# A change to a kernel

A Trainium2 kernel in raw Bass. Each change is traced through the code before it is run; then its result is given, and at the end why.

## The inputs

From the reference program:

~~~python
kernel_name = 'mk_seq_postln_d1_jaxref_r8_9f6494'
_drawn_inputs = setup_inputs
def setup_inputs(seed: int=0):
    np.random.seed(seed)
    _w = jnp.asarray
    def _L0_attn_setup():
        import jax, jax.numpy as jnp
        import numpy as np
        import math
        DIM = 128
        NUM_HEADS = 16
        HEAD_DIM = DIM // NUM_HEADS
        BATCH = 4
        SEQ = 512
        def _feature_map(x, R):
            x = x / math.sqrt(HEAD_DIM)
            proj = jnp.einsum('bhnd,dm->bhnm', x, R)
            sq_norm = jnp.sum(x * x, axis=-1, keepdims=True)
            return jnp.exp(proj - 0.5 * sq_norm)
        key = jax.random.key(seed)
        ks = jax.random.split(key, 10)
        s = 1.0 / math.sqrt(DIM)
        return {'x': jax.random.normal(ks[0], (BATCH, SEQ, DIM), dtype=jnp.float32), 'Wq': jax.random.normal(ks[1], (DIM, DIM), dtype=jnp.float32) * s, 'bq': jax.random.normal(ks[2], (DIM,), dtype=jnp.float32) * 0.01, 'Wk': jax.random.normal(ks[3], (DIM, DIM), dtype=jnp.float32) * s, 'bk': jax.random.normal(ks[4], (DIM,), dtype=jnp.float32) * 0.01, 'Wv': jax.random.normal(ks[5], (DIM, DIM), dtype=jnp.float32) * s, 'bv': jax.random.normal(ks[6], (DIM,), dtype=jnp.float32) * 0.01, 'Wo': jax.random.normal(ks[7], (DIM, DIM), dtype=jnp.float32) * s, 'bo': jax.random.normal(ks[8], (DIM,), dtype=jnp.float32) * 0.01, 'R': jax.random.normal(ks[9], (HEAD_DIM, HEAD_DIM), dtype=jnp.float32) * 0.4}
    _L0_attn_in = _L0_attn_setup()
    def _L0_ffn_setup():
        import jax, jax.numpy as jnp
        import numpy as np
        E, H, I, K = (8, 128, 256, 2)
        B, S = (4, 256)
        key = jax.random.key(seed)
        k1, k2, k3, k4 = jax.random.split(key, 4)
        x = jax.random.normal(k1, (B, S, H), dtype=jnp.float32)
        router_w = jax.random.uniform(k2, (E, H), dtype=jnp.float32, minval=-1.0, maxval=1.0) / np.sqrt(H).astype(np.float32)
        w13 = jax.random.normal(k3, (E, H, 2 * I), dtype=jnp.float32) * 0.02
        w2 = jax.random.normal(k4, (E, I, H), dtype=jnp.float32) * 0.02
        return {'x': x, 'router_w': router_w, 'w13': w13, 'w2': w2}
    _L0_ffn_in = _L0_ffn_setup()
    _d = {'L0_attn_x': _L0_attn_in['x'], 'L0_attn_Wq': _L0_attn_in['Wq'], 'L0_attn_bq': _L0_attn_in['bq'], 'L0_attn_Wk': _L0_attn_in['Wk'], 'L0_attn_bk': _L0_attn_in['bk'], 'L0_attn_Wv': _L0_attn_in['Wv'], 'L0_attn_bv': _L0_attn_in['bv'], 'L0_attn_Wo': _L0_attn_in['Wo'], 'L0_attn_bo': _L0_attn_in['bo'], 'L0_attn_R': _L0_attn_in['R'], 'L0_ffn_router_w': _L0_ffn_in['router_w'], 'L0_ffn_w13': _L0_ffn_in['w13'], 'L0_ffn_w2': _L0_ffn_in['w2']}
    _x0 = _d['L0_attn_x']
    _d['L0_attn_x'] = jax.random.normal(jax.random.fold_in(jax.random.key(seed), 1), (32, 256, 128), dtype=_x0.dtype)
    del _x0
    return _d
def setup_inputs(seed=0):
    import zlib
    import numpy as np
    out = dict(_drawn_inputs(seed))
    spreads = {}
    factors = {'L0_attn_bq': 8.0,
     'L0_attn_bk': 8.0,
     'L0_attn_bo': 8.0,
     'L0_ffn_router_w': 8.0,
     'L0_ffn_w13': 8.0,
     'L0_ffn_w2': 8.0}
    for name, (base, spread) in spreads.items():
        noise = np.random.default_rng([zlib.crc32(name.encode()), seed]).standard_normal(out[name].shape)
        drawn = base * np.exp(spread * noise) if base else spread * noise
        out[name] = jnp.asarray(drawn.astype(out[name].dtype))
    for name, factor in factors.items():
        out[name] = (out[name] * factor).astype(out[name].dtype)
    return out
~~~

## The kernel

This version passes the check below. Parts that the changes do not touch are left out, as marked.

~~~python
from contextlib import ExitStack
import numpy as np
import concourse.bass as bass
from concourse import mybir
ALU = mybir.AluOpType
ACT = mybir.ActivationFunctionType
F32 = mybir.dt.float32
F32R = mybir.dt.float32r
BF16 = mybir.dt.bfloat16
U32 = mybir.dt.uint32
I32 = mybir.dt.int32
AX_X = mybir.AxisListType.X
P = 128
DIM = 128
HEADS = 16
HEAD_DIM = DIM // HEADS
BATCHES, SEQ = 32, 256
TOKENS = BATCHES * SEQ
EXPERTS = 8
INNER = 256
TOP_K = 2
LN_EPS = 1e-5
GT = 4
GROUPS = TOKENS // (GT * P)
TILES = TOKENS // P
HALVES = 2
HALF_GROUPS = GROUPS // HALVES
CONSTANTS = 10
PAYLOAD = 4
ROW = DIM + PAYLOAD
CHOICES = TOP_K * TOKENS
HALF_CHOICES = CHOICES // HALVES
UNROLL = 12
BLOCKS = -(-(HALF_CHOICES // P + EXPERTS - 1) // UNROLL) * UNROLL
REGION = TOKENS // HALVES + P
HALF_ROWS = EXPERTS * REGION + UNROLL * P
FILLS = HALVES * (EXPERTS + UNROLL)
TURNS = HALVES * BLOCKS // UNROLL
LEAD = 4
HALF_PAIRS = HALF_GROUPS // 2
QUADS = HALF_GROUPS // 4
FIRST_PAIRS = TURNS // 2 + 1
def moe_kernel(nc, x, weights_fold, weights_rest, w13, w2, out):
    with ExitStack() as ctx:
        def sb(name, shape, dt=F32):
            return ctx.enter_context(nc.sbuf_tensor(name, shape, dt))
        def bank(name, shape, dt=F32):
            return ctx.enter_context(nc.psum_tensor(name, shape, dt))
        def sem(name):
            return ctx.enter_context(nc.semaphore(name))
        sorted_rows = nc.dram_tensor("sorted_rows", [HALVES * HALF_ROWS, ROW], F32, kind="Internal").ap()
        expert_out = nc.dram_tensor("expert_out", [CHOICES + FILLS * P, DIM], F32, kind="Internal").ap()
        fold_s = sb("fold_s", [P, 3 * DIM + 2])
        r_s, wq_s, wk_s = (fold_s[:, n * DIM:(n + 1) * DIM] for n in range(3))
        bq_s, bk_s = fold_s[:, 3 * DIM:3 * DIM + 1], fold_s[:, 3 * DIM + 1:3 * DIM + 2]
        rest_s = sb("rest_s", [P, 6 * DIM + EXPERTS])
        wqT_s, wkT_s, wvT_s, woT_s, bv_s, bo_s = (rest_s[:, n * DIM:(n + 1) * DIM] for n in range(6))
        router_in = rest_s[:, 6 * DIM:6 * DIM + EXPERTS]
        router_s = sb("router_s", [P, EXPERTS])
        w13_s = sb("w13_s", [P, EXPERTS, 2 * INNER])
        w13_hi = sb("w13_hi", [P, EXPERTS, 2 * INNER], F32R)
        w13_lo = sb("w13_lo", [P, EXPERTS, 2 * INNER], F32R)
        w2_s = sb("w2_s", [P, EXPERTS, 2, DIM])
        ident = sb("ident", [P, P])
        head_mask = sb("head_mask", [P, HEADS, HEAD_DIM])
        neg_half_sum = sb("neg_half_sum", [P, P])
        blk_r = sb("blk_r", [P, P])
        wqrT, wkrT = sb("wqrT", [P, P]), sb("wkrT", [P, P])
        bqr, bkr = sb("bqr", [P, 1]), sb("bkr", [P, 1])
        before = sb("before", [P, P], BF16)
        ones_b = sb("ones_b", [P, P], BF16)
        bo_split = sb("bo_split", [P, GT, DIM], BF16)
        bo_rest = sb("bo_rest", [P, 2, DIM])
        iota_e = sb("iota_e", [P, EXPERTS], U32)
# ... lines 75 to 82 left out
        blk_f = sb("blk_f", [P, BLOCKS])
        blk_row_i = sb("blk_row_i", [P, HALVES, BLOCKS], I32)
        blk_row_f = sb("blk_row_f", [P, HALVES, BLOCKS])
        ones8 = sb("ones8", [P, EXPERTS])
        x_all = sb("x_all", [P, TILES, DIM])
        x_in = sb("x_in", [P, GT, DIM])
        xT = sb("xT", [P, GT * P])
        q_sq, k_sq = sb("q_sq", [P, GT * P]), sb("k_sq", [P, GT * P])
        q_feat, k_feat = sb("q_feat", [P, GT * P]), sb("k_feat", [P, GT * P])
        k_tok = sb("k_tok", [P, GT, DIM])
        v_tok = sb("v_tok", [P, GT, DIM])
        kv_den = sb("kv_den", [P, 2, DIM + HEADS])
        den = sb("den", [P, GT, HEADS])
# ... lines 96 to 149 left out
        B = [bank(f"bank{n}", [P, 512]) for n in range(8)]
        fold_in, rest_in, xg_in = sem("fold_in"), sem("rest_in"), sem("xg_in")
# ... lines 152 to 160 left out
        c_pool, c_dve, c_pe, c_act = sem("c_pool"), sem("c_dve"), sem("c_pe"), sem("c_act")
        pe_xT, pe_q, pe_k, pe_v, pe_fq, pe_fk = (sem(n) for n in ("pe_xT", "pe_q", "pe_k", "pe_v", "pe_fq", "pe_fk"))
        pe_kT, pe_kv, pe_att, pe_attT, pe_wo = (sem(n) for n in ("pe_kT", "pe_kv", "pe_att", "pe_attT", "pe_wo"))
        pe_x2T, pe_logit, pe_place = (sem(n) for n in ("pe_x2T", "pe_logit", "pe_place"))
        ac_xT, ac_q2, ac_k2, ac_fq, ac_fk, ac_kT = (sem(n) for n in ("ac_xT", "ac_q2", "ac_k2", "ac_fq", "ac_fk", "ac_kT"))
        ac_attT, ac_x2T, ac_rows, ac_exp8 = (sem(n) for n in ("ac_attT", "ac_x2T", "ac_rows", "ac_exp8"))
        dv_v, dv_kv, dv_den, dv_z, dv_att = (sem(n) for n in ("dv_v", "dv_kv", "dv_den", "dv_z", "dv_att"))
        dv_res, dv_stat, dv_mv, dv_eps, pl_rstd, dv_shift = (sem(n) for n in ("dv_res", "dv_stat", "dv_mv", "dv_eps", "pl_rstd", "dv_shift"))
        dv_top, dv_idx, dv_gap, dv_cho, dv_both = (sem(n) for n in ("dv_top", "dv_idx", "dv_gap", "dv_cho", "dv_both"))
        dv_sum, dv_wd, dv_wd2, dv_w1, dv_pay = (sem(n) for n in ("dv_sum", "dv_wd", "dv_wd2", "dv_w1", "dv_pay"))
        dv_place, dv_pick, dv_slot = (sem(n) for n in ("dv_place", "dv_pick", "dv_slot"))
        tb, fill_ready, table_ready = sem("tb"), sem("fill_ready"), sem("table_ready")
        d_xT, d_h, d_hT, d_y = (sem(n) for n in ("d_xT", "d_h", "d_hT", "d_y"))
# ... lines 174 to 176 left out
        def x_group(n):
            return x_all[:, n * GT:(n + 1) * GT, :].rearrange("p (h t) d -> p h t d", h=2)
        def live(g):
            return not isinstance(g, int) or 0 <= g < GROUPS
        def first(g):
            return isinstance(g, int) and g == 0
        def bc(ap, axis, shape):
            return ap.unsqueeze(axis).to_broadcast(shape)
        def constants_stand(eng):
            eng.wait_ge(c_dve, CONSTANTS)
        def known(eng, value):
            return value if isinstance(value, int) else eng.compute_val(value)
        def stage_a_turns(eng, turn):
            def straight(lo, hi, h):
                for i in range(lo, hi):
                    turn(i, h, i % 2)
            def pairs(lo, hi, h):
                with eng.Fori(lo, hi, 2) as i:
                    turn(i, h, lo % 2)
                    turn(i + 1, h, (lo + 1) % 2)
# ... lines 197 to 218 left out
            def load_groups(lo, hi):
                with sp.Fori(lo, hi) as n:
                    group = x_tok[bass.ds(n, 1)].rearrange("n p h t d -> (n p) h t d")
                    constants_stand(sp)
                    sp.wait_ge(pe_xT, n)
                    sp.dma_start(x_in_v, group).then_inc(xg_in, 16)
            def fill(h):
                sp.wait_ge(fill_ready, h + 1)
                for s in scattered:
                    sp.wait_ge(s, (h + 1) * (16 * HALF_CHOICES // P // 2))
                starts = nc.values_load_multi_w_load_instructions(
                    fill_at[0:1, h, :], (mybir.EngineType.SP,), min_val=0, max_val=HALVES * HALF_ROWS - P,
                    skip_runtime_bounds_check_because="a region has a block's rows to spare")[1]
                for e in range(EXPERTS):
                    sp.dma_start(sorted_rows[bass.ds(starts[e], P), :], fill_rows[:, h * EXPERTS + e, :]
                                 ).then_inc(filled[h], 16)
# ... lines 235 to 244 left out
            def load_pair(b, g, again):
                if again is not None:
                    read = known(sp, again)
                    constants_stand(sp)
                    sp.wait_ge(f_add, read)
                src = pair[g] if isinstance(g, int) else \
                    pair[bass.ds(g, 1)].rearrange("n p h e -> (n p) h e")
                sp.dma_start(pair_in[:, b, :, :, :].rearrange("p h a b -> p h (a b)"), src
                             ).then_inc(pair_loaded[b], 16)
# ... lines 254 to 323 left out
            def turn(i, h, par):
                c, d = i - 2, i - 3
                def scatter(t, k):
                    pool.indirect_dma_start(
                        out=sorted_rows[:, :],
                        out_offset=bass.IndirectOffsetOnAxis(
                            ap=slots[:, 1 - par, t, k:k + 1], axis=0),
                        in_=rows_now[:, 1 - par, t, :],
                        in_offset=None).then_inc(scattered[1 - par], 16)
                if live(c):
                    pool.wait_ge(dv_eps, c + 1)
                    nc.gpsimd.tensor_tensor(rstd[:, :], var_eps[:, :], minus_half[:, :], ALU.pow).then_inc(pl_rstd, 1)
                if live(d):
                    ready = known(pool, d + 1)
                    constants_stand(pool)
                    pool.wait_ge(dv_slot, ready)
                    pool.wait_ge(dv_pay, ready)
                    for t in range(GT):
                        scatter(t, 0)
                        scatter(t, 1)
            pool.wait_ge(c_dve, CONSTANTS)
            stage_a_turns(pool, turn)
            def inverse_std(b, g, again):
                if again is not None:
                    pool.wait_ge(f_fin, again)
                pool.wait_ge(f_eps, g + 1)
                nc.gpsimd.tensor_tensor(rstd2[:, b, :], var_eps2[:, b, :], minus_half[:, :],
                                        ALU.pow).then_inc(f_rstd, 1)
# ... lines 352 to 371 left out
            pool.wait_ge(f_fin, HALF_GROUPS)
            with pool.Fori(QUADS, 2 * QUADS) as q:
                for b in range(4):
                    inverse_std(b, 4 * q + b, 4 * q + b - 3)
        @block.scalar
        def _(act):
            act.wait_ge(c_pe, 2)
            nc.scalar.activation(wqrT[:, :], B[0][:, 0:P], ACT.Copy).then_inc(c_act, 1)
            nc.scalar.activation(wkrT[:, :], B[1][:, 0:P], ACT.Copy).then_inc(c_act, 1)
            nc.scalar.activation(bqr[:, :], B[0][:, P:P + 1], ACT.Copy).then_inc(c_act, 1)
            nc.scalar.activation(bkr[:, :], B[1][:, P:P + 1], ACT.Copy).then_inc(c_act, 1)
            act.wait_ge(rest_in, 16)
            nc.scalar.activation(router_s[:, :], router_in, ACT.Copy, scale=2.0).then_inc(c_act, 1)
            act.wait_ge(c_act, 5)
            def round_weights(experts):
                for e in experts:
                    nc.scalar.activation(w13_hi[:, e, :], w13_s[:, e, :], ACT.Copy, scale=2.0).then_inc(w13_h, 1)
            def turn(i, h, par):
                n, a, b, c = i + 1, i, i - 1, i - 2
                if live(a):
                    act.wait_ge(pe_q, a + 1)
                    nc.scalar.activation(q_sq[:, :], B[1][:, :], ACT.Square, bias=bq_s[:, :]).then_inc(ac_q2, 1)
                if live(b):
                    act.wait_ge(pe_kT, b + 1)
                    nc.scalar.activation(k_tok[:, :, :], B[3][:, :].rearrange("p (t d) -> p t d", t=GT),
                                         ACT.Copy).then_inc(ac_kT, 1)
                if live(a):
                    act.wait_ge(pe_k, a + 1)
                    nc.scalar.activation(k_sq[:, :], B[2][:, :], ACT.Square, bias=bk_s[:, :]).then_inc(ac_k2, 1)
                if live(c):
                    act.wait_ge(dv_shift, c + 1)
                    if not (isinstance(c, int) and c < 2):
                        act.wait_ge(scattered[par], (c - par) * (8 * TOP_K * GT))
                    for t in range(GT):
                        st = nc.scalar.activation(rows_now[:, par, t, 0:DIM], resid[:, t, :], ACT.Identity,
                                                  bias=shift[:, t:t + 1], scale=rstd[:, t:t + 1])
                    st.then_inc(ac_rows, 1)
                if live(a):
                    act.wait_ge(pe_fq, a + 1)
                    if not first(a):
                        act.wait_ge(pe_att, a)
                    nc.scalar.activation(q_feat[:, :], B[1][:, :], ACT.Exp, bias=bqr[:, :]).then_inc(ac_fq, 1)
                if live(c):
                    act.wait_ge(pe_x2T, c + 1)
                    nc.scalar.activation(x2T[:, :, :], B[6][:, :].rearrange("p (t d) -> p t d", t=GT),
                                         ACT.Copy).then_inc(ac_x2T, 1)
                if live(a):
                    act.wait_ge(pe_fk, a + 1)
                    nc.scalar.activation(k_feat[:, :], B[2][:, :], ACT.Exp, bias=bkr[:, :]).then_inc(ac_fk, 1)
                if live(b):
                    act.wait_ge(pe_attT, b + 1)
                    nc.scalar.activation(attnT[:, :, :], B[4][:, :].rearrange("p (t d) -> p t d", t=GT),
                                         ACT.Copy).then_inc(ac_attT, 1)
                if live(n):
                    act.wait_ge(pe_xT, n + 1)
                    nc.scalar.activation(xT[:, :], B[0][:, :], ACT.Copy).then_inc(ac_xT, 1)
                if live(c):
                    act.wait_ge(dv_gap, c + 1)
                    nc.scalar.activation(exp8[:, :, :], gap8[:, :, :], ACT.Exp).then_inc(ac_exp8, 1)
                if isinstance(i, int) and 0 <= i < 4:
                    act.wait_ge(w13_in, 16)
                    round_weights(range(i * EXPERTS // 4, (i + 1) * EXPERTS // 4))
            stage_a_turns(act, turn)
            def silu(j, u):
                act.wait_ge(d_h, j + 1)
                nc.scalar.activation(silu_g[:, u % 2, :], B[u % 2][:, 0:INNER], ACT.Silu).then_inc(d_silu, 1)
            def hidden_out(j, u):
                act.wait_ge(d_hT, j + 1)
                nc.scalar.activation(hiddenT[:, u % 2, :], B[2 + u % 2][:, 0:INNER], ACT.Copy).then_inc(d_hTc, 1)
            def round_x(j, u):
                act.wait_ge(d_xT, j + 1)
                nc.scalar.activation(blk_xT_hi[:, u % 2, :], B[4 + u % 2][:, 0:P], ACT.Copy).then_inc(d_xTh, 1)
# ... lines 444 to 485 left out
        def _(dve):
# ... lines 487 to 499 left out
            nc.vector.scalar_tensor_tensor(blk_r[:, :], r_s[:, :], float(HEAD_DIM) ** -0.5, hm,
                                           ALU.mult, ALU.mult).then_inc(c_dve, 1)
            dve.wait_ge(rest_in, 16)
            nc.vector.tensor_copy(bo_split[0:1, :, :], bc(bo_s[0:1, :], 1, [1, GT, DIM])).then_inc(c_dve, 1)
            dve.wait_ge(c_dve, 12)
            nc.vector.tensor_tensor(bo_rest[0:1, 0, :], bo_s[0:1, :], bo_split[0:1, 0, :],
                                    ALU.subtract).then_inc(c_dve, 1)
            dve.wait_ge(c_dve, 13)
            nc.vector.tensor_copy(bo_split[32:33, :, :], bc(bo_rest[0:1, 0, :], 1, [1, GT, DIM])).then_inc(c_dve, 1)
            dve.wait_ge(c_dve, 14)
            nc.vector.tensor_copy(bo_rest[32:33, 0, :], bo_rest[0:1, 0, :]).then_inc(c_dve, 1)
            dve.wait_ge(c_dve, 15)
            nc.vector.tensor_tensor(bo_rest[32:33, 1, :], bo_rest[32:33, 0, :], bo_split[32:33, 0, :],
                                    ALU.subtract).then_inc(c_dve, 1)
            dve.wait_ge(c_dve, 16)
            nc.vector.tensor_copy(bo_split[64:65, :, :], bc(bo_rest[32:33, 1, :], 1, [1, GT, DIM])).then_inc(c_dve, 1)
            grouped = [P, GT, HEADS, HEAD_DIM]
            def turn(i, h, par):
                a, b, c, d = i, i - 1, i - 2, i - 3
                if live(c):
                    dve.wait_ge(pe_wo, c + 1)
                    if isinstance(c, int) and c < 3:
                        dve.wait_ge(x_in_a, 16 * 3)
                    else:
                        dve.wait_ge(x_in_b, 16 * (GROUPS - 3))
                    nc.vector.tensor_tensor(resid[:, :, :], B[5][:, :].rearrange("p (t d) -> p t d", t=GT),
                                            x_all[:, bass.ds(c * GT, GT), :], ALU.add).then_inc(dv_res, 1)
# ... lines 527 to 553 left out
                            slots[:, 1 - par, :, :].rearrange("p t k -> p k t"),
                            picked[:, :, :, :], AX_X, ALU.add).then_inc(dv_slot, 1)
                if live(c):
                    dve.wait_ge(pl_rstd, c + 1)
                    nc.vector.scalar_tensor_tensor(shift[:, :], meanvar[:, :, 0], -1.0, rstd[:, :],
                                                   ALU.mult, ALU.mult).then_inc(dv_shift, 1)
                if live(b):
                    dve.wait_ge(pe_kv, b + 1)
                    nc.vector.tensor_tensor(
                        kv_den[:, :, 0:DIM], B[3][:, 0:2 * DIM].rearrange("p (a d) -> p a d", a=2),
                        bc(hm, 1, [P, 2, DIM]), ALU.mult).then_inc(dv_kv, 1)
                if live(a):
                    dve.wait_ge(pe_v, a + 1)
                    nc.vector.tensor_tensor(v_tok[:, :, :], B[0][:, :].rearrange("p (t d) -> p t d", t=GT),
                                            bc(bv_s[:, :], 1, [P, GT, DIM]), ALU.add).then_inc(dv_v, 1)
                if live(b):
                    dve.wait_ge(pe_att, b + 1)
                    att = [B[4 + m][:, 0:2 * (DIM + HEADS)].rearrange("p (t d) -> p t d", t=2) for m in range(2)]
                    for m in range(2):
                        st = nc.vector.tensor_scalar(den[:, 2 * m:2 * m + 2, :], att[m][:, :, DIM:DIM + HEADS],
                                                     1e-8, None, ALU.add)
                    st.then_inc(dv_den, 1)
                    dve.wait_ge(dv_den, b + 1)
                    nc.vector.reciprocal(zrec[:, :, :], den[:, :, :]).then_inc(dv_z, 1)
                    dve.wait_ge(dv_z, b + 1)
                    for m in range(2):
                        st = nc.vector.tensor_tensor(
                            attn[:, 2 * m:2 * m + 2, :].rearrange("p t (h e) -> p t h e", h=HEADS),
                            att[m][:, :, 0:DIM].rearrange("p t (h e) -> p t h e", h=HEADS),
                            bc(zrec[:, 2 * m:2 * m + 2, :], 3, [P, 2, HEADS, HEAD_DIM]), ALU.mult)
                    st.then_inc(dv_att, 1)
                if live(c):
                    constants_stand(dve)
                    dve.wait_ge(pe_logit, c + 1)
                    for t in range(GT):
                        st = nc.vector.max(top8[:, t, :], B[7][:, t * EXPERTS:(t + 1) * EXPERTS])
                    st.then_inc(dv_top, 1)
                    constants_stand(dve)
# ... lines 592 to 595 left out
                    nc.vector.tensor_tensor(gap8[:, :, :], top8[:, :, :], top8[:, :, 0:1].to_broadcast([P, GT, 8]),
                                            ALU.subtract).then_inc(dv_gap, 1)
                    dve.wait_ge(dv_idx, c + 1)
                    nc.vector.tensor_tensor(
# ... lines 600 to 614 left out
                    nc.vector.tensor_copy(pay[:, :, DIM + 1:DIM + 2], idx8[:, :, 1:2])
                    dve.wait_ge(dv_wd2, c + 1)
                    nc.vector.reciprocal(pay[:, :, DIM + 2:DIM + 3], wden2[:, :].unsqueeze(2)).then_inc(dv_w1, 1)
                    dve.wait_ge(dv_w1, c + 1)
                    nc.vector.scalar_tensor_tensor(pay[:, :, DIM + 3:DIM + 4], exp8[:, :, 1:2], -1.0,
                                                   pay[:, :, DIM + 2:DIM + 3], ALU.add, ALU.mult).then_inc(dv_pay, 1)
                if isinstance(i, int) and i == GROUPS:
                    table_counts(0)
                    table_blocks(0)
                if isinstance(i, int) and 0 <= i < 4:
                    for e in range(i * EXPERTS // 4, (i + 1) * EXPERTS // 4):
                        dve.wait_ge(w13_h, e + 1)
                        nc.vector.scalar_tensor_tensor(w13_lo[:, e, :], w13_s[:, e, :], 2.0,
                                                       w13_hi[:, e, :].bitcast(F32),
                                                       ALU.mult, ALU.subtract).then_inc(w13_l, 1)
            def table_counts(h):
                n = 9 * h
                ends = place[:, (h + 1) * (HALF_GROUPS + 1) - 1, GT, :]
                nc.vector.tensor_copy(fill_at[:, h, :], ends).then_inc(fill_ready, 1)
                nc.vector.tensor_tensor(count_f[:, :], ends, region_f[:, h, :], ALU.subtract).then_inc(tb, 1)
                dve.wait_ge(tb, n + 1)
                nc.vector.tensor_scalar(count_i[:, :], count_f[:, :], float(P - 1), None, ALU.add).then_inc(tb, 1)
                dve.wait_ge(tb, n + 2)
                nc.vector.tensor_scalar(nblk_i[:, :], count_i[:, :], P.bit_length() - 1, None,
                                        ALU.arith_shift_right).then_inc(tb, 1)
                dve.wait_ge(tb, n + 3)
                nc.vector.tensor_copy(nblk_f[:, :], nblk_i[:, :]).then_inc(tb, 1)
                dve.wait_ge(tb, n + 4)
                nc.vector.tensor_tensor_scan(end_f[:, :], ones8[:, :], nblk_f[:, :], 0.0,
                                             ALU.mult, ALU.add).then_inc(tb, 1)
                nc.vector.tensor_scalar(skip_f[:, :], nblk_f[:, :], -float(P), float(REGION),
                                        ALU.mult, ALU.add).then_inc(tb, 1)
            def table_blocks(h):
                n = 9 * h
                dve.wait_ge(tb, n + 6)
                shape = [P, BLOCKS, EXPERTS]
                nc.vector.tensor_tensor(past[:, :, :], bc(end_f[:, :], 1, shape), bc(blk_f[:, :], 2, shape),
                                        ALU.is_le).then_inc(tb, 1)
                dve.wait_ge(tb, n + 7)
                nc.vector.tensor_tensor(past_skip[:, :, :], past[:, :, :], bc(skip_f[:, :], 1, shape),
                                        ALU.mult).then_inc(tb, 1)
                mine = slice(h * BLOCKS, (h + 1) * BLOCKS)
                nc.vector.tensor_reduce(blk_expert[:, mine], past[:, :, :], AX_X, ALU.add)
                dve.wait_ge(tb, n + 8)
                nc.vector.tensor_reduce(blk_skip[:, :], past_skip[:, :, :], AX_X, ALU.add).then_inc(tb, 1)
                dve.wait_ge(tb, n + 9)
                nc.vector.tensor_scalar(blk_expert_i[:, LEAD + h * BLOCKS:LEAD + (h + 1) * BLOCKS], blk_expert[:, mine], float(EXPERTS - 1), None, ALU.min)
                nc.vector.tensor_tensor(blk_row[:, mine], blk_skip[:, :], blk_row_f[:, h, :],
                                        ALU.add).then_inc(table_ready, 1)
            stage_a_turns(dve, turn)
            def xT_copy(j, u):
                dve.wait_ge(d_xTh, j + 1)
                nc.vector.tensor_tensor(blk_xT_lo[:, u % 2, :], B[4 + u % 2][:, 0:P],
                                        blk_xT_hi[:, u % 2, :].bitcast(F32), ALU.subtract).then_inc(d_xTc, 1)
            def gate_up(j, u):
                dve.wait_ge(d_silu, j + 1)
                nc.vector.tensor_tensor(hidden[:, u % 2, :], silu_g[:, u % 2, :], B[u % 2][:, INNER:2 * INNER],
                                        ALU.mult).then_inc(d_mul, 1)
            def weigh(j, u, again):
                dve.wait_ge(d_y, j + 1)
                if again is not None:
                    dve.wait_ge(blk_stored[u], again)
                nc.vector.scalar_tensor_tensor(blk_out[:, u, :], B[6 + u % 2][:, 0:DIM], blk_w[:, u:u + 1],
                                               blk_in[:, u, 0:DIM], ALU.mult, ALU.add).then_inc(d_yw, 1)
# ... lines 679 to 694 left out
            def pair_sum(b, g, loads, half):
                if half == 0:
                    dve.wait_ge(pair_loaded[b], 16 * loads)
                pr = pair_in[:, b, half, :, :].rearrange("p t (k d) -> p t k d", k=TOP_K)
                st = nc.vector.tensor_tensor(x_all[:, bass.ds(g * GT + 2 * half, 2), :],
                                             pr[:, :, 0, :], pr[:, :, 1, :], ALU.add)
                if half == 1:
                    st.then_inc(f_add, 1)
            def pair_stats(b, g, half):
                if half == 0:
                    added = known(dve, g + 1)
                    constants_stand(dve)
                    dve.wait_ge(f_add, added)
                mine = x_all[:, bass.ds(g * GT + 2 * half, 2), :]
                for t in range(2):
                    st = nc.vector.bn_stats(stats2[:, b, 2 * half + t, :], mine[:, t, :])
                if half == 1:
                    st.then_inc(f_stat, 1)
            def pair_var(b, g):
                measured = known(dve, g + 1)
                constants_stand(dve)
                dve.wait_ge(f_stat, measured)
                for t in range(GT):
                    st = nc.vector.bn_aggr(meanvar2[:, b, t, :], stats2[:, b, t, :])
                st.then_inc(f_mv, 1)
                dve.wait_ge(f_mv, g + 1)
                nc.vector.tensor_scalar(var_eps2[:, b, :], meanvar2[:, b, :, 1], LN_EPS, None,
                                        ALU.add).then_inc(f_eps, 1)
            def pair_shift(b, g):
                dve.wait_ge(f_rstd, g + 1)
                nc.vector.scalar_tensor_tensor(shift2[:, b, :], meanvar2[:, b, :, 0], -1.0, rstd2[:, b, :],
                                               ALU.mult, ALU.mult).then_inc(f_shift, 1)
# ... lines 727 to 780 left out
            def quad_turn(q, start):
                for b in range(4):
                    g = 4 * q + b
                    for half in range(2):
                        pair_sum(b, g, HALF_PAIRS + q - QUADS + 1 if b < 2 else q - QUADS + 1, half)
                    for half in range(2):
                        pair_stats(b, g, half)
                    if not (start and b == 0):
                        pair_shift((b - 1) % 4, g - 1)
                    pair_var(b, g)
# ... lines 791 to 795 left out
        def _(pe):
            pe.wait_ge(c_dve, 11)
            nc.tensor.matmul(B[0][:, 0:P], wq_s[:, :], blk_r[:, :], start=True, stop=True)
            nc.tensor.matmul(B[0][:, P:P + 1], blk_r[:, :], bq_s[:, :], start=True, stop=True).then_inc(c_pe, 1)
            nc.tensor.matmul(B[1][:, 0:P], wk_s[:, :], blk_r[:, :], start=True, stop=True)
            nc.tensor.matmul(B[1][:, P:P + 1], blk_r[:, :], bk_s[:, :], start=True, stop=True).then_inc(c_pe, 1)
            pe.wait_ge(c_act, 5)
            pe.wait_ge(c_dve, 17)
            def turn(i, h, par):
                n, a, b, c, d = i + 1, i, i - 1, i - 2, i - 3
                if live(a):
                    pe.wait_ge(ac_xT, a + 1)
                    if not first(a):
                        pe.wait_ge(ac_fq, a)
                    nc.tensor.matmul(B[1][:, :], wqT_s[:, :], xT[:, :], start=True, stop=True).then_inc(pe_q, 1)
                if live(b):
                    pe.wait_ge(ac_fk, b + 1)
                    if not first(b):
                        pe.wait_ge(dv_kv, b)
                    for t in range(GT):
                        mm = nc.tensor.transpose(B[3][:, t * P:(t + 1) * P], k_feat[:, t * P:(t + 1) * P], ident[:, :])
                    mm.then_inc(pe_kT, 1)
                if live(d):
                    pe.wait_ge(dv_both, d + 1)
                    at = 64
                    nc.tensor.matmul(B[7][:, at:at + GT * EXPERTS], before[:, :],
                                     either[:, :, :].rearrange("p t e -> p (t e)"), start=True, stop=False,
                                     skip_group_check=True)
                    for t in range(GT):
                        lo = (t + 1) * EXPERTS
                        mm = nc.tensor.matmul(B[7][:, at + lo:at + (GT + 1) * EXPERTS], ones_b[:, :],
                                              either[:, 0:GT - t, :].rearrange("p t e -> p (t e)"),
                                              start=False, stop=(t == GT - 1), skip_group_check=True)
                    mm.then_inc(pe_place, 1)
                if live(a):
                    if not first(a):
                        pe.wait_ge(ac_fk, a)
                    nc.tensor.matmul(B[2][:, :], wkT_s[:, :], xT[:, :], start=True, stop=True).then_inc(pe_k, 1)
                if live(b):
                    pe.wait_ge(ac_kT, b + 1)
                    pe.wait_ge(dv_v, b + 1)
                    for m in range(2):
                        for t in range(2):
                            mm = nc.tensor.matmul(B[3][:, m * DIM:(m + 1) * DIM], k_tok[:, 2 * m + t, :],
                                                  v_tok[:, 2 * m + t, :], start=(t == 0), stop=(t == 1))
                    mm.then_inc(pe_kv, 1)
                if live(a):
                    pe.wait_ge(ac_q2, a + 1)
                    nc.tensor.matmul(B[1][:, :], wqrT[:, :], xT[:, :], start=True, stop=False)
                    nc.tensor.matmul(B[1][:, :], neg_half_sum[:, :], q_sq[:, :], start=False, stop=True).then_inc(pe_fq, 1)
                    for t in range(GT):
                        mm = nc.tensor.matmul(B[0][:, t * P:(t + 1) * P], xT[:, t * P:(t + 1) * P], wvT_s[:, :],
                                              start=True, stop=True)
                    mm.then_inc(pe_v, 1)
                if live(b):
                    pe.wait_ge(ac_fq, b + 1)
                    pe.wait_ge(dv_kv, b + 1)
                    if not first(b):
                        pe.wait_ge(ac_attT, b)
                        pe.wait_ge(dv_res, b)
                    for t in range(GT):
                        mm = nc.tensor.matmul(B[4 + t // 2][:, (t % 2) * (DIM + HEADS):(t % 2 + 1) * (DIM + HEADS)],
                                              q_feat[:, t * P:(t + 1) * P], kv_den[:, t // 2, :], start=True, stop=True)
                    mm.then_inc(pe_att, 1)
                if live(c):
                    pe.wait_ge(ac_rows, c + 1)
                    if not first(c):
                        pe.wait_ge(ac_x2T, c)
                    for t in range(GT):
                        mm = nc.tensor.transpose(B[6][:, t * P:(t + 1) * P], rows_now[:, par, t, 0:DIM], ident[:, :])
                    mm.then_inc(pe_x2T, 1)
                if live(a):
                    pe.wait_ge(ac_k2, a + 1)
                    nc.tensor.matmul(B[2][:, :], wkrT[:, :], xT[:, :], start=True, stop=False)
                    nc.tensor.matmul(B[2][:, :], neg_half_sum[:, :], k_sq[:, :], start=False, stop=True).then_inc(pe_fk, 1)
                if live(b):
                    pe.wait_ge(dv_att, b + 1)
                    for t in range(GT):
                        mm = nc.tensor.transpose(B[4][:, t * P:(t + 1) * P], attn[:, t, :], ident[:, :])
                    mm.then_inc(pe_attT, 1)
                if live(n):
                    pe.wait_ge(xg_in, 16 * (n + 1))
                    if live(a):
                        pe.wait_ge(dv_v, a + 1)
                    for t in range(GT):
                        mm = nc.tensor.transpose(B[0][:, t * P:(t + 1) * P], x_in[:, t, :], ident[:, :])
                    mm.then_inc(pe_xT, 1)
                if live(c):
                    pe.wait_ge(ac_x2T, c + 1)
# ... lines 885 to 899 left out
            def experts_of(lo, count):
                return nc.values_load_multi_w_load_instructions(
                    blk_expert_i[0:1, bass.ds(lo + LEAD, count)], (mybir.EngineType.PE,),
                    min_val=0, max_val=EXPERTS - 1,
                    skip_runtime_bounds_check_because="the table holds a count of experts, at most the last")[1]
            def xT_blk(i, u, start):
                j = i * UNROLL + u
                pe.wait_ge(blk_loaded[u], 16 * (i + 1))
                if not start:
                    pe.wait_ge(d_xTc, j - 1)
                nc.tensor.transpose(B[4 + u % 2][:, 0:P], blk_in[:, u, 0:DIM], ident[:, :]).then_inc(d_xT, 1)
            def up(j, u, e, start):
                pe.wait_ge(d_xTc, j + 1)
                if not start:
                    pe.wait_ge(d_mul, j - 1)
                parts = [(blk_xT_hi, w13_hi), (blk_xT_hi, w13_lo), (blk_xT_lo, w13_hi)]
                for n, (rows, weights) in enumerate(parts):
                    mm = nc.tensor.matmul(B[u % 2][:, :], rows[:, u % 2, :],
                                          weights[:, bass.ds(e, 1), :].rearrange("p a i -> p (a i)"),
                                          start=(n == 0), stop=(n == 2))
                mm.then_inc(d_h, 1)
            def hidT(j, u, start):
                pe.wait_ge(d_mul, j + 1)
                if not start:
                    pe.wait_ge(d_hTc, j - 1)
                for c in range(2):
                    mm = nc.tensor.transpose(B[2 + u % 2][:, c * P:(c + 1) * P], hidden[:, u % 2, c * P:(c + 1) * P],
                                             ident[:, :])
                mm.then_inc(d_hT, 1)
            def down(j, u, e, start):
                pe.wait_ge(d_hTc, j + 1)
                if not start:
                    pe.wait_ge(d_yw, j - 1)
                for c in range(2):
                    mm = nc.tensor.matmul(B[6 + u % 2][:, 0:DIM], hiddenT[:, u % 2, c * P:(c + 1) * P],
                                          w2_s[:, bass.ds(e, 1), c, :].rearrange("p a d -> p (a d)"),
                                          start=(c == 0), stop=(c == 1))
                mm.then_inc(d_y, 1)
# ... lines 938 to 970 left out
def kernel(**inputs):
# ... lines 972 to 992 left out
    for name, a in laid.items():
        a = _np.ascontiguousarray(a)
        arrays[f"in_{name}"] = a
        args.append(nc.dram_tensor(f"in_{name}", a.shape, _mybir.dt.from_np(a.dtype), kind="ExternalInput").ap())
    args.append(nc.dram_tensor("out_0", (BATCHES, SEQ, DIM), _mybir.dt.float32, kind="ExternalOutput").ap())
# ... lines 998 to 1001 left out
~~~

## The check

Each version is built for the chip and then run in the instruction-level simulator with its race detector on. The run must end, and the outputs must be finite and agree with the reference within bounds. A version can fail by a data race, a semaphore race, a deadlock, NaN or inf, wrong values, a read of memory that it has not written, or a refusal by the build. The simulator fills memory that was never written with NaN and refuses most reads of bytes that still belong to an earlier tile.

## Change 1, to the kernel above

~~~diff
--- before.py
+++ after.py
@@ -37,6 +37,7 @@
 FILLS = HALVES * (EXPERTS + UNROLL)
 TURNS = HALVES * BLOCKS // UNROLL
 LEAD = 4
+Q, K, V, QR, KR = range(5)
 HALF_PAIRS = HALF_GROUPS // 2
 QUADS = HALF_GROUPS // 4
 FIRST_PAIRS = TURNS // 2 + 1
@@ -65,7 +66,8 @@
         head_mask = sb("head_mask", [P, HEADS, HEAD_DIM])
         neg_half_sum = sb("neg_half_sum", [P, P])
         blk_r = sb("blk_r", [P, P])
-        wqrT, wkrT = sb("wqrT", [P, P]), sb("wkrT", [P, P])
+        proj_hi = sb("proj_hi", [P, 5, DIM], F32R)
+        proj_lo = sb("proj_lo", [P, 5, DIM], F32R)
         bqr, bkr = sb("bqr", [P, 1]), sb("bkr", [P, 1])
         before = sb("before", [P, P], BF16)
         ones_b = sb("ones_b", [P, P], BF16)
@@ -86,7 +88,8 @@
         ones8 = sb("ones8", [P, EXPERTS])
         x_all = sb("x_all", [P, TILES, DIM])
         x_in = sb("x_in", [P, GT, DIM])
-        xT = sb("xT", [P, GT * P])
+        xT_hi = sb("xT_hi", [P, GT * P], F32R)
+        xT_lo = sb("xT_lo", [P, GT * P], F32R)
         q_sq, k_sq = sb("q_sq", [P, GT * P]), sb("k_sq", [P, GT * P])
         q_feat, k_feat = sb("q_feat", [P, GT * P]), sb("k_feat", [P, GT * P])
         k_tok = sb("k_tok", [P, GT, DIM])
@@ -164,7 +167,7 @@
         pe_x2T, pe_logit, pe_place = (sem(n) for n in ("pe_x2T", "pe_logit", "pe_place"))
         ac_xT, ac_q2, ac_k2, ac_fq, ac_fk, ac_kT = (sem(n) for n in ("ac_xT", "ac_q2", "ac_k2", "ac_fq", "ac_fk", "ac_kT"))
         ac_attT, ac_x2T, ac_rows, ac_exp8 = (sem(n) for n in ("ac_attT", "ac_x2T", "ac_rows", "ac_exp8"))
-        dv_v, dv_kv, dv_den, dv_z, dv_att = (sem(n) for n in ("dv_v", "dv_kv", "dv_den", "dv_z", "dv_att"))
+        dv_xT, dv_v, dv_kv, dv_den, dv_z, dv_att = (sem(n) for n in ("dv_xT", "dv_v", "dv_kv", "dv_den", "dv_z", "dv_att"))
         dv_res, dv_stat, dv_mv, dv_eps, pl_rstd, dv_shift = (sem(n) for n in ("dv_res", "dv_stat", "dv_mv", "dv_eps", "pl_rstd", "dv_shift"))
         dv_top, dv_idx, dv_gap, dv_cho, dv_both = (sem(n) for n in ("dv_top", "dv_idx", "dv_gap", "dv_cho", "dv_both"))
         dv_sum, dv_wd, dv_wd2, dv_w1, dv_pay = (sem(n) for n in ("dv_sum", "dv_wd", "dv_wd2", "dv_w1", "dv_pay"))
@@ -375,14 +378,16 @@
                     inverse_std(b, 4 * q + b, 4 * q + b - 3)
         @block.scalar
         def _(act):
+            act.wait_ge(rest_in, 16)
+            nc.scalar.activation(proj_hi[:, Q:V + 1, :], rest_s[:, 0:3 * DIM].rearrange("p (n d) -> p n d", n=3),
+                                 ACT.Copy).then_inc(c_act, 1)
+            nc.scalar.activation(router_s[:, :], router_in, ACT.Copy, scale=2.0).then_inc(c_act, 1)
             act.wait_ge(c_pe, 2)
-            nc.scalar.activation(wqrT[:, :], B[0][:, 0:P], ACT.Copy).then_inc(c_act, 1)
-            nc.scalar.activation(wkrT[:, :], B[1][:, 0:P], ACT.Copy).then_inc(c_act, 1)
+            nc.scalar.activation(proj_hi[:, QR, :], B[0][:, 0:P], ACT.Copy).then_inc(c_act, 1)
+            nc.scalar.activation(proj_hi[:, KR, :], B[1][:, 0:P], ACT.Copy).then_inc(c_act, 1)
             nc.scalar.activation(bqr[:, :], B[0][:, P:P + 1], ACT.Copy).then_inc(c_act, 1)
             nc.scalar.activation(bkr[:, :], B[1][:, P:P + 1], ACT.Copy).then_inc(c_act, 1)
-            act.wait_ge(rest_in, 16)
-            nc.scalar.activation(router_s[:, :], router_in, ACT.Copy, scale=2.0).then_inc(c_act, 1)
-            act.wait_ge(c_act, 5)
+            act.wait_ge(c_act, 6)
             def round_weights(experts):
                 for e in experts:
                     nc.scalar.activation(w13_hi[:, e, :], w13_s[:, e, :], ACT.Copy, scale=2.0).then_inc(w13_h, 1)
@@ -424,7 +429,7 @@
                                          ACT.Copy).then_inc(ac_attT, 1)
                 if live(n):
                     act.wait_ge(pe_xT, n + 1)
-                    nc.scalar.activation(xT[:, :], B[0][:, :], ACT.Copy).then_inc(ac_xT, 1)
+                    nc.scalar.activation(xT_hi[:, :], B[0][:, :], ACT.Copy).then_inc(ac_xT, 1)
                 if live(c):
                     act.wait_ge(dv_gap, c + 1)
                     nc.scalar.activation(exp8[:, :, :], gap8[:, :, :], ACT.Exp).then_inc(ac_exp8, 1)
@@ -513,9 +518,17 @@
                                     ALU.subtract).then_inc(c_dve, 1)
             dve.wait_ge(c_dve, 16)
             nc.vector.tensor_copy(bo_split[64:65, :, :], bc(bo_rest[32:33, 1, :], 1, [1, GT, DIM])).then_inc(c_dve, 1)
-            grouped = [P, GT, HEADS, HEAD_DIM]
+            dve.wait_ge(c_act, 1)
+            nc.vector.tensor_tensor(proj_lo[:, Q:V + 1, :], rest_s[:, 0:3 * DIM].rearrange("p (n d) -> p n d", n=3),
+                                    proj_hi[:, Q:V + 1, :].bitcast(F32), ALU.subtract).then_inc(c_dve, 1)
+            dve.wait_ge(c_act, 3)
+            nc.vector.tensor_tensor(proj_lo[:, QR, :], B[0][:, 0:P], proj_hi[:, QR, :].bitcast(F32),
+                                    ALU.subtract).then_inc(c_dve, 1)
+            dve.wait_ge(c_act, 4)
+            nc.vector.tensor_tensor(proj_lo[:, KR, :], B[1][:, 0:P], proj_hi[:, KR, :].bitcast(F32),
+                                    ALU.subtract).then_inc(c_dve, 1)
             def turn(i, h, par):
-                a, b, c, d = i, i - 1, i - 2, i - 3
+                n, a, b, c, d = i + 1, i, i - 1, i - 2, i - 3
                 if live(c):
                     dve.wait_ge(pe_wo, c + 1)
                     if isinstance(c, int) and c < 3:
@@ -557,6 +570,8 @@
                     dve.wait_ge(pl_rstd, c + 1)
                     nc.vector.scalar_tensor_tensor(shift[:, :], meanvar[:, :, 0], -1.0, rstd[:, :],
                                                    ALU.mult, ALU.mult).then_inc(dv_shift, 1)
+                if isinstance(i, int) and i == GROUPS:
+                    table_counts(0)
                 if live(b):
                     dve.wait_ge(pe_kv, b + 1)
                     nc.vector.tensor_tensor(
@@ -582,6 +597,12 @@
                             att[m][:, :, 0:DIM].rearrange("p t (h e) -> p t h e", h=HEADS),
                             bc(zrec[:, 2 * m:2 * m + 2, :], 3, [P, 2, HEADS, HEAD_DIM]), ALU.mult)
                     st.then_inc(dv_att, 1)
+                if isinstance(i, int) and i == GROUPS:
+                    table_blocks(0)
+                if live(n):
+                    dve.wait_ge(ac_xT, n + 1)
+                    nc.vector.tensor_tensor(xT_lo[:, :], B[0][:, :], xT_hi[:, :].bitcast(F32),
+                                            ALU.subtract).then_inc(dv_xT, 1)
                 if live(c):
                     constants_stand(dve)
                     dve.wait_ge(pe_logit, c + 1)
@@ -618,9 +639,6 @@
                     dve.wait_ge(dv_w1, c + 1)
                     nc.vector.scalar_tensor_tensor(pay[:, :, DIM + 3:DIM + 4], exp8[:, :, 1:2], -1.0,
                                                    pay[:, :, DIM + 2:DIM + 3], ALU.add, ALU.mult).then_inc(dv_pay, 1)
-                if isinstance(i, int) and i == GROUPS:
-                    table_counts(0)
-                    table_blocks(0)
                 if isinstance(i, int) and 0 <= i < 4:
                     for e in range(i * EXPERTS // 4, (i + 1) * EXPERTS // 4):
                         dve.wait_ge(w13_h, e + 1)
@@ -799,15 +817,21 @@
             nc.tensor.matmul(B[0][:, P:P + 1], blk_r[:, :], bq_s[:, :], start=True, stop=True).then_inc(c_pe, 1)
             nc.tensor.matmul(B[1][:, 0:P], wk_s[:, :], blk_r[:, :], start=True, stop=True)
             nc.tensor.matmul(B[1][:, P:P + 1], blk_r[:, :], bk_s[:, :], start=True, stop=True).then_inc(c_pe, 1)
-            pe.wait_ge(c_act, 5)
-            pe.wait_ge(c_dve, 17)
+            pe.wait_ge(c_act, 6)
+            pe.wait_ge(c_dve, 20)
+            def project(bank, which, stop=True):
+                parts = [(proj_hi, xT_hi), (proj_lo, xT_hi), (proj_hi, xT_lo)]
+                for p, (weights, moving) in enumerate(parts):
+                    mm = nc.tensor.matmul(B[bank][:, :], weights[:, which, :], moving[:, :],
+                                          start=(p == 0), stop=(stop and p == 2))
+                return mm
             def turn(i, h, par):
                 n, a, b, c, d = i + 1, i, i - 1, i - 2, i - 3
                 if live(a):
-                    pe.wait_ge(ac_xT, a + 1)
+                    pe.wait_ge(dv_xT, a + 1)
                     if not first(a):
                         pe.wait_ge(ac_fq, a)
-                    nc.tensor.matmul(B[1][:, :], wqT_s[:, :], xT[:, :], start=True, stop=True).then_inc(pe_q, 1)
+                    project(1, Q).then_inc(pe_q, 1)
                 if live(b):
                     pe.wait_ge(ac_fk, b + 1)
                     if not first(b):
@@ -815,6 +839,10 @@
                     for t in range(GT):
                         mm = nc.tensor.transpose(B[3][:, t * P:(t + 1) * P], k_feat[:, t * P:(t + 1) * P], ident[:, :])
                     mm.then_inc(pe_kT, 1)
+                if live(a):
+                    if not first(a):
+                        pe.wait_ge(ac_fk, a)
+                    project(2, K).then_inc(pe_k, 1)
                 if live(d):
                     pe.wait_ge(dv_both, d + 1)
                     at = 64
@@ -827,10 +855,6 @@
                                               either[:, 0:GT - t, :].rearrange("p t e -> p (t e)"),
                                               start=False, stop=(t == GT - 1), skip_group_check=True)
                     mm.then_inc(pe_place, 1)
-                if live(a):
-                    if not first(a):
-                        pe.wait_ge(ac_fk, a)
-                    nc.tensor.matmul(B[2][:, :], wkT_s[:, :], xT[:, :], start=True, stop=True).then_inc(pe_k, 1)
                 if live(b):
                     pe.wait_ge(ac_kT, b + 1)
                     pe.wait_ge(dv_v, b + 1)
@@ -841,11 +865,13 @@
                     mm.then_inc(pe_kv, 1)
                 if live(a):
                     pe.wait_ge(ac_q2, a + 1)
-                    nc.tensor.matmul(B[1][:, :], wqrT[:, :], xT[:, :], start=True, stop=False)
+                    project(1, QR, stop=False)
                     nc.tensor.matmul(B[1][:, :], neg_half_sum[:, :], q_sq[:, :], start=False, stop=True).then_inc(pe_fq, 1)
                     for t in range(GT):
-                        mm = nc.tensor.matmul(B[0][:, t * P:(t + 1) * P], xT[:, t * P:(t + 1) * P], wvT_s[:, :],
-                                              start=True, stop=True)
+                        tile = slice(t * P, (t + 1) * P)
+                        for p, (rows, weights) in enumerate([(xT_hi, proj_hi), (xT_hi, proj_lo), (xT_lo, proj_hi)]):
+                            mm = nc.tensor.matmul(B[0][:, tile], rows[:, tile], weights[:, V, :],
+                                                  start=(p == 0), stop=(p == 2))
                     mm.then_inc(pe_v, 1)
                 if live(b):
                     pe.wait_ge(ac_fq, b + 1)
@@ -866,7 +892,7 @@
                     mm.then_inc(pe_x2T, 1)
                 if live(a):
                     pe.wait_ge(ac_k2, a + 1)
-                    nc.tensor.matmul(B[2][:, :], wkrT[:, :], xT[:, :], start=True, stop=False)
+                    project(2, KR, stop=False)
                     nc.tensor.matmul(B[2][:, :], neg_half_sum[:, :], k_sq[:, :], start=False, stop=True).then_inc(pe_fk, 1)
                 if live(b):
                     pe.wait_ge(dv_att, b + 1)
~~~

### Trace

1. The hunks, in order.
 - `Q, K, V, QR, KR = range(5)`: new indices.
 - `wqrT`, `wkrT` give way to `proj_hi`, `proj_lo` ([P, 5, DIM], F32R).
 - `xT` gives way to `xT_hi`, `xT_lo` (F32R, 512 columns).
 - New semaphore `dv_xT`.
 - ACT preamble: `rest_in` work comes first; six increments of `c_act`; reads of banks 0 and 1.
 - ACT turn: writes `xT_hi`.
 - DVE preamble: three subtractions into `proj_lo`, taking `c_dve` to 20; `grouped` goes; `n` is added.
 - DVE turn: `table_counts(0)` and `table_blocks(0)` move earlier; `xT_lo` from bank 0 is new.
 - PE: waits of 6 and 20; `project`; the K projection goes before the placement matmuls; Q, K, QR, KR and V use three products.

2. Names. `rest_s[:, 0:3 * DIM]` covers `wqT_s, wkT_s, wvT_s`, and `Q:V + 1` is 0:3, so the slots are Q=0, K=1, V=2. QR=3 comes from bank 0 (`wq_s` with `blk_r`) and KR=4 from bank 1. Every slot of `proj_hi` has one ACT writer and every slot of `proj_lo` one DVE writer. The printed uses of `xT`, `wqrT` and `wkrT` are all replaced. `grouped` has no printed use; some lines of the DVE turn are left out, so only printed uses can be checked.

3. Preamble counts. ACT increments `c_act`: proj_hi 1, router_s 2, QR 3, KR 4, bqr 5, bkr 6. DVE waits 1, 3 and 4 before the matching reads of `proj_hi`. `c_dve` is 17 after the last `bo_split` copy, then 18, 19, 20. PE waits `c_act` 6 and `c_dve` 20 before the first transpose or projection, so both halves exist and banks 0 and 1 have been read out.

4. Can the preamble cycle? ACT's first two instructions need only `rest_in`. The third needs `c_pe` 2; PE needs `c_dve` 11, which DVE passes before its new waits. DVE then needs `c_act` 4, which follows from `c_pe` 2. PE's waits of 6 and 20 come after its own `c_pe` increments. The chain has no cycle.

5. Does anything keep ACT and DVE off the same bank in the preamble? DVE reads `B[0][:, 0:P]` after `c_act` 3, while ACT goes on to KR and then reads `B[0][:, P:P + 1]` for bqr. Nothing orders that read with DVE's. Likewise DVE reads `B[1][:, 0:P]` after `c_act` 4, and ACT's bkr reads `B[1][:, P:P + 1]` with no order. All four are reads, at disjoint columns, and no byte is written. The Trainium skill's PSUM page says that ScalarE and VectorE reads of one bank and quadrant at the same time collide on the chip, reads against reads included. This is therefore a real hardware hazard. As a conflict over bytes it does not exist: neither side changes data. Whether the check's detector counts a read-read pair in one bank is not shown. This stays open as the main risk.

6. Operand legality. F32R tiles feed both sides of each matmul product, as with `blk_xT_hi` and `w13_hi`. Each is written in F32R by ACT Copy or DVE `tensor_tensor`, and the hi tiles are read back through `.bitcast(F32)`. The subtractions take at most one PSUM input: `B[0]` with SBUF `xT_hi`. Output widths are 512 or 128 fp32 columns, within one bank. In the QR and KR groups three F32R products are followed by a fp32 `neg_half_sum` product with `start=False`. The accumulation is fp32 in PSUM in both cases, and both operands within each instruction share a dtype.

7. Groups. `project(1, QR, stop=False)` starts with p == 0 and leaves stop off; the following matmul stops it. `project(1, Q)` stops at p == 2. V uses start and stop per 128-column tile of bank 0, one group finishing before the next begins, so clearing bits of the bank loses no partial sum.

8. First trips of bank 0. In the turn with n = 0, PE transposes into bank 0 and `pe_xT` becomes 1; ACT writes `xT_hi`, `ac_xT` 1; DVE waits `ac_xT` 1, writes `xT_lo`, `dv_xT` 1. In turn 0 PE waits `dv_xT` 1 before Q and later writes V into bank 0. ACT's read is ordered before DVE's read, and DVE's before PE's write. DVE then reads V after `pe_v` 1, and PE's transposes for n = 1 wait `dv_v` 1.

9. Reuse at a middle trip, i = 7. ACT writes `xT_hi` for n = 8 after `pe_xT` 9. PE issues that transpose after Q, K, QR, V and KR of group 7, and the tensor engine page states that matmuls complete in program order. DVE's earlier read of `xT_hi` is behind `dv_xT` 8, which PE waited for. DVE writes `xT_lo` for group 8 after `ac_xT` 9, hence after the same PE reads. Neither buffer is overwritten early.

10. Cycle through the new DVE wait? In turn i DVE waits `ac_xT` n+1. Before it ACT needs `pe_fq`, `pe_x2T`, `pe_fk`, `pe_attT` and `pe_xT`. PE needs, before its transpose of n, `dv_v` a+1, `dv_att` b+1 and `ac_rows` c+1. Those depend on DVE's shift, v and attention work, all issued before the new wait. `ac_exp8` needs `dv_gap`, but sits after `ac_xT` on ACT, and `pe_logit` sits after `pe_xT` on PE while its DVE wait is later. The order closes without a cycle.

11. K moved up. It waits `ac_fk` a, which the preceding b block already waits for as b+1. In turn 5 both are 5. Bank 2 has then been read by ACT's Exp for group 4. The placement matmuls still wait `dv_both` d+1 and use bank 7, so the swap involves separate banks.

12. Table move, at i = 16. Half 0 is groups 0 to 7: eight groups provide 64 scatters, and `fill` waits 512 on each of two parities. Its last placement belongs to d = 7, turn 10. At i = 16 the row `place[:, 8, GT, :]` is finished well before. `table_counts` gives `tb` 6 increments and `table_blocks` waits 6, 7, 8, 9 in the same order. Intervening DVE work does not increment `tb` in printed lines.

13. End of stage A. At i = 15, n = 16 is not live on ACT, PE or DVE, so no `dv_xT` beyond 16 is awaited. In the rolled loop the three engines use the same `live(n)` rule; its bounds are partly left out.

14. Values and space. hi·hi + lo·hi + hi·lo omits only lo·lo, the same scheme as the expert weights. Added SBUF is 5120 − 1024 + 2048 = 6144 bytes per partition; the total cannot be formed from printed lines.

15. Weighing. Data order, counts, groups and tables close. The riskiest new ordinary access is DVE's bank 0 read into `xT_lo`, closed by `pe.wait_ge(dv_xT, a + 1)`. The remaining fault is the unordered ACT and DVE reads of banks 0 and 1 in step 5, which would be a bank conflict if the detector counts reads against reads. With no written byte involved, a pass is the likelier forecast, with B as the alternative.

Verdict before the run: it passes the check (chance of passing: 66 in 100).

### Result

The version failed with a data race.

~~~text
PsumBankConflict: PSUM bank conflict (core 0): DVE READ(bank0) and the earlier Activation READ(bank0) both use PSUM bank 0, partitions 0-31, and nothing orders them: the earlier instruction is Activation instruction #5 and engine DVE is only synchronized with Activation instructions through #3.
Prior Instruction I-1965 : ACT Activation out=[dt.float32@bqr_set:[[1, 128], [1, 1]]] in=[dt.float32@bank0_set+128:[[512, 128], [1, 1]], 0, 1, 0] func=ActivationFunctionType.Copy  update:S[c_act]++1
Current Instruction I-3000 : DVE TensorTensor wait:S[c_act]>=3 out=[dt.float32r@proj_lo_set+384:[[640, 128], [1, 128]]] in=[dt.float32@bank0_set:[[512, 128], [1, 128]], dt.float32@proj_hi_set+384:[[640, 128], [1, 128]]] op=AluOpType.subtract  update:S[c_dve]++1
~~~

## Trying a fix

Step 5 found this fault. In the message, `bqr_set` is Activation #5, the read at bank0+128; the DVE subtraction into `proj_lo_set+384` waits only for `c_act` 3. A repair must wait for 5. Bank 1 has the same slip: 4 must become 6, for `bkr`.

~~~diff
--- before.py
+++ after.py
@@ -522,8 +522,8 @@
             nc.vector.tensor_tensor(proj_lo[:, Q:V + 1, :], rest_s[:, 0:3 * DIM].rearrange("p (n d) -> p n d", n=3),
                                     proj_hi[:, Q:V + 1, :].bitcast(F32), ALU.subtract).then_inc(c_dve, 1)
-            dve.wait_ge(c_act, 3)
+            dve.wait_ge(c_act, 5)
             nc.vector.tensor_tensor(proj_lo[:, QR, :], B[0][:, 0:P], proj_hi[:, QR, :].bitcast(F32),
                                     ALU.subtract).then_inc(c_dve, 1)
-            dve.wait_ge(c_act, 4)
+            dve.wait_ge(c_act, 6)
             nc.vector.tensor_tensor(proj_lo[:, KR, :], B[1][:, 0:P], proj_hi[:, KR, :].bitcast(F32),
                                     ALU.subtract).then_inc(c_dve, 1)
~~~

At `c_act` 5 both ACT reads of bank 0 are done, and at 6 both of bank 1. ACT reaches 6 with `rest_in` and `c_pe` 2 alone, so the longer waits close no cycle; all totals stay. In the turns `ac_xT` separates the readers of bank 0. What remains is a later fault that the early stop hid, in left-out lines or in the mixed F32R and fp32 groups; a pass is likelier. Chance of passing: 85 in 100.

The patched version passed the check.

The run confirms the cure under the check: both DVE subtractions now follow ACT's last preamble reads of banks 0 and 1; the patched version was not run on a chip. "A repair must wait for 5" and "4 must become 6" are too strict: the reads may be ordered either way. ACT could instead wait for `c_dve` 19 before its `bqr` copy and for 20 before its `bkr` copy, or issue each bias copy before the DVE subtraction's producer, with the DVE waits counted anew; neither was tried. No run shows alone that the bank 1 pair needs an order, but the bank rule asks for one, since a wait of 4 leaves the `bkr` read unordered. Given up: the freedom of bank 0's subtraction to run beside ACT's KR copy, and of bank 1's to run beside the `bqr` copy.

## Why change 1 failed

The deciding rule is in the Trainium skill's PSUM page: two engines may not access one bank and quadrant at once, at any column, reads against reads included. Before the change, the printed DVE preamble read neither bank. A chip would be exposed too: if the reads overlap in time, the page gives `PSUM_COLLISION` and mostly wrong read data. Whether they overlap on a chip is not run.

The trace in hindsight. Step 5 found the exact pair, cited the page's rule and kept it open as the main risk. Its sentence "As a conflict over bytes it does not exist" is true but is not the test that matters: the page says semaphores must guard by bank and quadrant, not by address. The check's terms as printed do not say whether its detector counts two reads.

The false step is step 15: "With no written byte involved, a pass is the likelier forecast". It weighed written bytes, without support, over the bank rule that step 5 had cited. The numbers needed were already in step 3: waits of 3 and 4 against increments 5 and 6 on the `bqr` and `bkr` copies.

The bank 1 pair of step 5 was named by no message; the patched version orders it as well.

To carry over. When a change gives a second engine a read or a write of a PSUM bank, find every access by another engine to the same bank and quadrant, at any column and for reads too, and see that each is ordered before or after it. A wait for the producer of the other operand is not enough by itself when that producer's engine goes on to access the bank after it and nothing orders that later access.
